# A change to a kernel

A Trainium2 kernel in raw Bass. Each change is traced through the code before it is run; then its result is given, and at the end why.

## The inputs

From the reference program:

~~~python
kernel_name = 'mk_conv_seq_d1_conv_nhwc192_r4_ff4c45'
~~~

The reference program's inputs, by name, type and shape:

~~~text
x: float32 [16, 56, 56, 48]
L0_conv_norm1_g: float32 [48]
L0_conv_norm1_b: float32 [48]
L0_conv_qkv_w: float32 [48, 144]
L0_conv_qkv_b: float32 [144]
L0_conv_rpb_table: float32 [169, 6]
L0_conv_proj_w: float32 [48, 48]
L0_conv_proj_b: float32 [48]
L0_conv_norm2_g: float32 [48]
L0_conv_norm2_b: float32 [48]
L0_conv_fc1_w: float32 [48, 192]
L0_conv_fc1_b: float32 [192]
L0_conv_fc2_w: float32 [192, 48]
L0_conv_fc2_b: float32 [48]
~~~

## The kernel

This version passes the check below. Parts that the changes do not touch are left out, as marked.

~~~python
import numpy as np
import concourse.bass as bass
from concourse import mybir
from contextlib import ExitStack
B, H, W, C = 16, 56, 56, 48
WS, SS, NH = 7, 3, 6
N = WS * WS
HD = C // NH
HID = 4 * C
NWX = W // WS
EPS = 1e-5
UW = 16
UNITS = B * (H // WS) * NWX // UW
EDGE = UNITS - UNITS // (H // WS)
TOK = UW * N
CH = 7
PT = TOK // CH
HALF = TOK // 2
PAIRS = UW // 2
G, HP = 2, 3
GP = 64
AP_ = GP + N
FULL = 128
# ... lines 24 to 29 stand in the diff
SX, SWT = 4096.0, 64.0
SQ = 16.0
SB = SQ * SQ
SM = 4096.0
SV = 64.0
SO = 256.0
LOGP = 8 * float(np.log(2.0))
WQ = 0
WK = FULL
WV = 2 * FULL
WF1 = WV + C
WF1B = WF1 + FULL
WP = WF1B + 2 * FULL
WCOLS = WP + C
HTOK = 4 * PT
GW = HTOK + FULL - PT
TLAG = 3
PLAG = 5
def exists(u):
    return not isinstance(u, int) or 0 <= u < UNITS
def done(u):
    return min(max(u + 1, 0), UNITS) if isinstance(u, int) else u + 1
def wait(engine, semaphore, value):
    if not (isinstance(value, int) and value <= 0):
        engine.wait_ge(semaphore, value)
def t_pair(t, slot):
    return (t - 1, slot - TLAG) if slot >= TLAG else (t - 2, slot - TLAG + PAIRS)
def v_pair(t, slot):
    return (t - 1, slot - PLAG) if slot >= PLAG else (t - 2, slot - PLAG + PAIRS)
def lin_at(t, k):
    if not isinstance(t, int):
        return 6 * t + 1 + k
    return (4 * done(t) + (min(k, 4) if exists(t + 1) else 0) + done(t - 4) + (1 if k > 4 and exists(t - 3) else 0)
            + done(t - 1) + (1 if k > 5 and exists(t) else 0))
def swin_block_kernel(nc, x, weights, gains, shifts, w2, b2, rpb, headrow_d, grow_d, maskt, ident, onescol, out):
    f32, f16 = mybir.dt.float32, mybir.dt.float16
    ALU, ACT, AX = mybir.AluOpType, mybir.ActivationFunctionType, mybir.AxisListType
    ctx = ExitStack()
    with ctx:
        def sb(name, shape, dt, within=ctx):
            return within.enter_context(nc.sbuf_tensor(name, shape, dt))
        def sem(name):
            return ctx.enter_context(nc.semaphore(name))
        xres = sb("xres", [PT, UNITS, CH * C], f32)
        nmean = sb("nmean", [PT, CH], f32)
        xc = [sb(f"xc{i}", [PT, CH, C], f32) for i in range(2)]
        sq = sb("sq", [PT, CH, C], f32)
        ssum = sb("ssum", [PT, CH], f32)
        sqsum = sb("sqsum", [PT, CH], f32)
        var = sb("var", [PT, CH], f32)
        rstd = sb("rstd", [PT, CH], f32)
        mhalf = sb("mhalf", [PT, CH], f32)
        xn = sb("xn", [PT, CH, C], f32)
        xtok = sb("xtok", [PT, CH, FULL], f16)
        wh = sb("wh", [HL, WCOLS], f16)
        wl = sb("wl", [HL, WCOLS], f16)
        w2h = sb("w2h", [128, 3, C], f16)
        w2l = sb("w2l", [128, 3, C], f16)
        b2t = sb("b2t", [PT, C], f32)
        idt = sb("idt", [FULL, FULL], f16)
        banks = [ctx.enter_context(nc.psum_tensor(f"bank{i}", [128, 512], f32)) for i in range(7)]
        psT = ctx.enter_context(nc.psum_tensor("psT", [128, 1024], f16))
        lin, sc, st, po = banks[0], banks[1:3], banks[3:5], banks[5:7]
        s_x = [sem(f"x_loaded{i}") for i in range(2)]
        s_const = sem("constants_loaded")
        s_prep = sem("weights_prepared")
        s_prep_p = sem("shift_products")
        s_link = sem("preparation_chain")
# ... lines 98 to 103 left out
        s_pow = sem("rstd_ready")
        s_xn = sem("normalized")
        s_xhi = sem("x_high_ready")
        s_xlo = sem("x_low_ready")
        s_xtp = sem("x_transposed")
        s_xT = sem("xT_ready")
        s_lin = sem("lin_full")
        s_linfree = sem("lin_free")
        s_high = sem("qk_high_ready")
# ... lines 113 to 119 stand in the diff
        s_mtp = sem("m_transposed")
        s_mT = sem("mT_ready")
        s_mrow = sem("m_rows_written")
        s_st = sem("tscores_full")
        s_exp = sem("probs_ready")
        s_pl = sem("probs_low_ready")
        s_pv = sem("pv_done")
        s_rsum = sem("rsum_ready")
# ... lines 128 to 130 left out
        s_otp = sem("o_transposed")
        s_OT = sem("OT_ready")
        s_pads = sem("mlp_pads_ready")
        s_h = sem("hidden_full")
        s_g = sem("gelu_ready")
        s_gl = sem("gelu_low_ready")
        s_x1b = sem("x1_with_bias")
# ... lines 138 to 144 stand in the diff
            nc.vector.tensor_reduce(ssum[:, :], x_of(u), AX.X, ALU.add).then_inc(s_sum, 1)
        def ln_mean(dve, n):
            dve.wait_ge(s_sum, n)
            nc.vector.tensor_scalar(nmean[:, :], ssum[:, :], -1.0 / C, None, ALU.mult).then_inc(s_mean, 1)
        def ln_centre(pool, u, par, n):
            wait(pool, s_xn, n - 2)
            pool.wait_ge(s_mean, n)
            nc.gpsimd.tensor_tensor(xc[par][:, :, :], x_of(u), nmean[:, :].unsqueeze(2).to_broadcast([PT, CH, C]),
                                    ALU.add).then_inc(s_xc, 1)
        def ln_square(act, par, n):
            wait(act, s_sqsum, n - 1)
            act.wait_ge(s_xc, n)
            nc.scalar.activation(sq[:, :, :], xc[par][:, :, :], ACT.Square).then_inc(s_sq, 1)
        def ln_sum_squares(dve, n):
            dve.wait_ge(s_sq, n)
            wait(dve, s_var, n - 1)
            nc.vector.tensor_reduce(sqsum[:, :], sq[:, :, :], AX.X, ALU.add).then_inc(s_sqsum, 1)
        def ln_variance(dve, n):
            dve.wait_ge(s_sqsum, n)
            nc.vector.tensor_scalar(var[:, :], sqsum[:, :], 1.0 / C, EPS, ALU.mult, ALU.add).then_inc(s_var, 1)
        def ln_rsqrt(pool, n):
            wait(pool, s_xn, n - 1)
            pool.wait_ge(s_var, n)
            nc.gpsimd.tensor_tensor(rstd[:, :], var[:, :], mhalf[:, :], ALU.pow).then_inc(s_pow, 1)
        def ln_scale(pool, par, n):
            wait(pool, s_xlo, n - 1)
            pool.wait_ge(s_pow, n + 1)
            nc.gpsimd.tensor_tensor(xn[:, :, :], xc[par][:, :, :], rstd[:, :].unsqueeze(2).to_broadcast([PT, CH, C]),
                                    ALU.mult).then_inc(s_xn, 1)
        def ln_high(act, n):
            act.wait_ge(s_xn, n)
            wait(act, s_xtp, n - 1)
            nc.scalar.activation(xtok[:, :, 0:C], xn[:, :, :], ACT.Copy, scale=SX).then_inc(s_xhi, 1)
        def ln_low(dve, n):
            dve.wait_ge(s_xhi, n)
            nc.vector.scalar_tensor_tensor(xtok[:, :, C:2 * C], xn[:, :, :], SX, xtok[:, :, 0:C],
                                           ALU.mult, ALU.subtract).then_inc(s_xlo, 1)
        def x_transposes(pe, n):
            pe.wait_ge(s_xlo, n)
            for c in range(CH):
                i = nc.tensor.transpose(psT[:, c * PT:(c + 1) * PT], xtok[:, c, :], idt[0:PT, 0:PT])
            i.then_inc(s_xtp, 1)
        actx = ExitStack()
        ctx.enter_context(actx)
# ... lines 189 to 194 stand in the diff
        rpb32 = sba("rpb32", [AP_, 2, COLS], f32)
        mask32 = sba("mask32", [AP_, 4, COLS], f32)
# ... lines 197 to 213 stand in the diff
        m16 = sba("m16", [AP_, FULL], f16)
        mT = sba("mT", [HP * UW, AP_], f16)
        p32 = [sba(f"p32_{i}", [AP_, 2, HP, N], f32) for i in range(4)]
        ph = [sba(f"ph{i}", [AP_, HP, 2, GP], f16) for i in range(4)]
        pl = [sba(f"pl{i}", [AP_, HP, 2, GP], f16) for i in range(4)]
        rsum = sba("rsum", [AP_, 2, 4 * HP * 2 * G], f32)
        on = sba("on", [AP_, PAIRS, C], f32)
        otok = sba("otok", [AP_, PAIRS, FULL], f16)
        OT = sba("OT", [HL, TOK + FULL - PT], f16)
        def v_src(w, g):
            return lin[w * GP:w * GP + N, 0:PAIRS * C].rearrange("p (a g d) -> p a g d", g=G, d=HD)[:, :, g, :]
        def v_dst(V, par, w, g):
            return V[par][g * GP:g * GP + N, w, :, :, g * CP:g * CP + HD].rearrange("p a h d -> p (a h) d")
# ... lines 227 to 242 left out
        def wrapped(u, late):
            return u >= EDGE if isinstance(u, int) else late
        block = actx.enter_context(nc.Block())
        @block.sync
        def _(sp):
            def load(u, par):
                wait(sp, s_x[par], 8 * (u - par))
# ... lines 250 to 271 stand in the diff
            nc.gpsimd.memset(mhalf[:, :], -0.5).then_inc(s_pow, 1)
            pool.wait_ge(s_pow, 1)
            def step(t, par, late):
                def low(u, p):
                    pool.wait_ge(s_exp, PAIRS * u + p + 1)
                    nc.gpsimd.tensor_tensor(pl[p % 4][:, :, :, 0:N].rearrange("p a w n -> p w a n"), p32[p % 4][:, :, :, :],
                                            ph[p % 4][:, :, :, 0:N].rearrange("p a w n -> p w a n"),
                                            ALU.subtract).then_inc(s_pl, 1)
                for s in range(PAIRS):
                    u, p = t_pair(t, s)
                    if exists(u):
                        low(u, p)
                    if exists(t + 2):
                        if s == 1:
                            ln_centre(pool, t + 2, par, t + 3)
                        if s == 3:
# ... lines 288 to 307 stand in the diff
        @block.scalar
# ... lines 309 to 319 stand in the diff
                    for w in range(2):
                        for g in range(G):
                            i = nc.scalar.activation(v_dst(Vh, par, w, g), v_src(w, g), ACT.Copy, scale=SV / (SX * SWT))
                    i.then_inc(s_vhigh, 1)
                def exp(u, p):
                    act.wait_ge(s_st, PAIRS * u + p + 1)
                    wait(act, s_pv, PAIRS * u + p - 3)
                    src = st[p % 2][0:AP_, 0:2 * COLS].rearrange("p (w a n) -> p w a n", w=2, n=N)
                    nc.scalar.activation(ph[p % 4][:, :, :, 0:N].rearrange("p a w n -> p w a n"), src, ACT.Exp,
                                         scale=1.0 / SB)
                    nc.scalar.activation(p32[p % 4][:, :, :, :], src, ACT.Exp, scale=1.0 / SB).then_inc(s_exp, 1)
                for s in range(PAIRS):
# ... lines 332 to 337 left out
                    u, p = t_pair(t, s)
                    if exists(u):
                        exp(u, p)
                    if exists(t - 3) and s == 1:
                        act.wait_ge(s_otp, done(t - 3))
                        nc.scalar.activation(OT[:, 0:TOK].rearrange("p (w n) -> p w n", n=N),
                                             psT[0:HL, :].rearrange("p (w n) -> p w n", n=GP)[:, :, 0:N],
# ... lines 345 to 355 stand in the diff
                    if exists(t + 2) and s == 7:
                        act.wait_ge(s_xtp, done(t + 2))
                        nc.scalar.activation(xT[par][:, :, 0:N], psT[0:HL, 0:TOK].rearrange("p (w n) -> p w n", n=N),
                                             ACT.Copy).then_inc(s_xT, 1)
            def prepare():
                act.wait_ge(s_prep, 1)
            attention_phase(act, step, prepare)
        @block.tensor
        def _(pe):
            pe.wait_ge(s_const, NCONST)
            nc.tensor.matmul(banks[0][0:HL, 0:WF1], shift[:, 0, :], w32[0:C, 0:WF1], start=True, stop=True).then_inc(s_prep_p, 1)
            nc.tensor.matmul(banks[1][0:HL, 0:WP - WF1], shift[:, 1, :], w32[0:C, WF1:WP], start=True, stop=True)\
              .then_inc(s_prep_p, 1)
            def step(t, par, late):
                def lin_free(k):
                    wait(pe, s_linfree, lin_at(t, k))
                def qk_piece(j):
                    col = (WK, WQ)[j // 2]
                    if j == 0:
                        pe.wait_ge(s_xT, done(t + 1))
                    lin_free(j)
                    tok = xT[1 - par][:, 8 * (j % 2):8 * (j % 2) + 8, 0:N]
                    nc.tensor.matmul(lin[:, 0:HALF], wh[:, col:col + FULL], tok, start=True, stop=False)
                    nc.tensor.matmul(lin[:, 0:HALF], wl[:, col:col + FULL], tok, start=False, stop=True).then_inc(s_lin, 1)
                def v_piece():
                    lin_free(5)
                    for p in range(PAIRS):
                        tok = xT[par][:, 2 * p:2 * p + 2, :].rearrange("p w n -> p (w n)")
                        dst = lin[:, p * C:(p + 1) * C]
                        nc.tensor.matmul(dst, tok, wh[:, WV:WV + C], start=True, stop=False)
                        i = nc.tensor.matmul(dst, tok, wl[:, WV:WV + C], start=False, stop=True)
                    i.then_inc(s_lin, 1)
                def bias_pair(bank, table, in_last_strip, p, start):
                    kind = 2 * in_last_strip
                    if p % 4 == 3:
                        src = table[:, kind:kind + 2, :]
                    else:
                        src = table[:, kind:kind + 1, :].to_broadcast([AP_, 2, COLS])
                    nc.tensor.matmul(bank[:, 0:2 * COLS].rearrange("p (w n) -> p w n", w=2), idt[0:AP_, :], src,
                                     start=start, stop=False, skip_group_check=True)
# ... lines 396 to 422 stand in the diff
                    if p == 0:
                        pe.wait_ge(s_linfree, lin_at(t, 0))
                    if p % 4 == 0:
                        wait(pe, s_norm, 2 * (u - 1) + p // 4 + 1)
                    for hp in range(HP):
                        at = (p % 4 * HP + hp) * 2 * G * CP
                        dst = po[p // 4][:, at:at + 2 * G * CP].rearrange("p (w n) -> p w n", w=2)
                        for k, (pr, v) in enumerate(((ph, Vh), (ph, Vl), (pl, Vh))):
                            i = nc.tensor.matmul(dst, pr[p % 4][:, hp, :, :].rearrange("p w n -> p (w n)"),
                                                 v[upar][:, :, p, hp, :], start=(k == 0), stop=(k == 2))
                    i.then_inc(s_pv, 1)
                for s in range(PAIRS):
# ... lines 435 to 437 left out
                    if s + 1 < PAIRS and exists(t):
                        scores(t, par, s + 1)
                    if s + 1 == PAIRS and exists(t + 1):
                        scores(t + 1, 1 - par, 0)
                    if exists(t - 1) and s == 0:
                        pe.wait_ge(s_m16, done(t - 1))
                        pe.wait_ge(s_xT, done(t + 1))
                        nc.tensor.transpose(psT[:, 0:AP_], m16[:, :], idt[0:AP_, 0:AP_]).then_inc(s_mtp, 1)
                    if exists(t - 3) and s == 1:
                        pe.wait_ge(s_olo, done(t - 3))
                        pe.wait_ge(s_mT, done(t - 1))
                        for k in range(PAIRS):
                            i = nc.tensor.transpose(psT[:, k * FULL:k * FULL + AP_], otok[:, k, :], idt[0:AP_, 0:AP_])
# ... lines 451 to 456 left out
                    if exists(t - 3) and s == 4:
                        pe.wait_ge(s_OT, done(t - 3))
                        lin_free(4)
                        for c in range(CH):
                            tok = OT[:, c * PT:c * PT + FULL]
                            dst = lin[:, c * C:(c + 1) * C]
                            nc.tensor.matmul(dst, tok, wh[:, WP:WP + C], start=True, stop=False)
                            i = nc.tensor.matmul(dst, tok, wl[:, WP:WP + C], start=False, stop=True)
# ... lines 465 to 467 left out
                    if exists(t + 2) and s == 7:
                        wait(pe, s_mT, done(t - 1))
                        wait(pe, s_OT, done(t - 3))
                        x_transposes(pe, t + 3)
            def prepare():
                pe.wait_ge(s_prep, 1)
            attention_phase(pe, step, prepare)
        @block.vector
        def _(dve):
            chain = [0]
            def link(i):
# ... lines 479 to 486 stand in the diff
            nc.vector.memset(xtok[:, :, HL:FULL], 0.0)
            nc.vector.memset(otok[:, :, 2 * C:HL], SO)
            nc.vector.memset(otok[:, :, HL:FULL], 0.0)
            nc.vector.memset(on[:, :, :], 0.0)
            nc.vector.memset(OT[:, TOK:TOK + FULL - PT], 0.0)
            for k in (*ph, *pl):
                nc.vector.memset(k[:, :, :, N:GP], 1.0)
            nc.vector.memset(m16[:, :], 0.0)
            flat = "p w n -> p (w n)"
# ... lines 496 to 511 stand in the diff
                    for w in range(2):
                        for g in range(G):
# ... lines 514 to 521 stand in the diff
                        wait(dve, s_m16, done(t - 1))
                    nc.vector.tensor_reduce(rowmax[:, 2 * p:2 * p + 2, :],
                                            sc[p % 2][0:AP_, 0:2 * COLS].rearrange("p (a n) -> p a n", n=N),
                                            AX.X, ALU.max).then_inc(s_max, 1)
                def invert_sums(b):
                    dve.wait_ge(s_pv, PAIRS * (t - 2) + 4 * b + 4)
                    sums = po[b][0:AP_, 0:4 * HP * 2 * G * CP].rearrange("p (a d) -> p a d", d=CP)[:, :, HD]
                    nc.vector.reciprocal(rsum[:, b, :], sums).then_inc(s_rsum, 1)
                def normalize(b):
                    dve.wait_ge(s_rsum, 2 * (t - 2) + b + 1)
                    for w in range(2):
                        r = slice(w * GP, w * GP + N)
                        o = po[b][r, 0:4 * HP * 2 * G * CP].rearrange("p (a w g d) -> p a w g d", w=2, g=G, d=CP)[:, :, w, :, :]
                        dst = on[r, 4 * b:4 * b + 4, :].rearrange("p a (h g d) -> p (a h) g d", g=G, d=HD)
                        rs = rsum[r, b, :].rearrange("p (a w g) -> p a w g", w=2, g=G)[:, :, w, :]
                        i = nc.vector.tensor_tensor(dst, o[:, :, :, 0:HD], rs.unsqueeze(3).to_broadcast([N, 4 * HP, G, HD]),
                                                    ALU.mult)
                    i.then_inc(s_norm, 1)
                for s in range(PAIRS):
# ... lines 541 to 547 left out
                    if exists(t):
                        rmax(s)
                    if exists(t + 2) and s == 0:
                        ln_mean(dve, t + 3)
                    if exists(t + 2) and s == 3:
                        ln_variance(dve, t + 3)
                    if exists(t + 1):
                        if s == 1 or s == 2:
# ... lines 556 to 571 stand in the diff
                        nc.vector.tensor_copy(mT[:, :], psT[0:HP * UW, 0:AP_]).then_inc(s_mT, 1)
                    if exists(t - 2) and s == 2:
                        normalize(0)
                    if exists(t - 3) and s == 5:
                        dve.wait_ge(s_lin, lin_at(t, 4) + 1)
                        y = lin[0:PT, 0:CH * C].rearrange("p (c n) -> p c n", n=C)
                        nc.vector.scalar_tensor_tensor(x_of(t - 3), y, 1.0 / (SO * SWT), x_of(t - 3),
# ... lines 579 to 591 stand in the diff
                        v_low()
                    if exists(t) and s == 7:
                        dve.wait_ge(s_max, PAIRS * done(t))
                        nc.vector.tensor_scalar(m16[:, 0:HP * UW].rearrange("p (a w) -> p a w", a=HP),
                                                rowmax[:, :, :].rearrange("p w a -> p a w"), -1.0 / SM, LOGP * SB / SM,
                                                ALU.mult, ALU.add).then_inc(s_m16, 1)
                    if exists(t - 2) and s == 7:
                        dve.wait_ge(s_ohi, done(t - 2))
                        nc.vector.tensor_tensor(otok[:, :, C:2 * C], on[:, :, :], otok[:, :, 0:C],
                                                ALU.subtract).then_inc(s_olo, 1)
            def prepare():
                dve.wait_ge(s_const, NCONST)
                dve.wait_ge(s_prep_p, 2)
                row = w32[2 * C:HL, :]
                link(nc.vector.tensor_tensor(row[:, 0:WF1], row[:, 0:WF1], banks[0][2 * C:HL, 0:WF1], ALU.add))
                link(nc.vector.tensor_tensor(row[:, WF1:WP], row[:, WF1:WP], banks[1][2 * C:HL, 0:WP - WF1], ALU.add))
# ... lines 608 to 616 stand in the diff
                for k, (hi, lo) in enumerate(((bs_h, None), (bt_h, bt_l))):
                    for a in range(4):
                        both = p32[a][:, 0, :, :].rearrange(f)
                        link(nc.vector.tensor_tensor(both, mask32[:, a, :], rpb32[:, k, :], ALU.add))
                        link(nc.vector.tensor_scalar(hi[:, a, :], both, SB, None, ALU.mult))
                        if lo is not None:
                            link(nc.vector.scalar_tensor_tensor(lo[:, a, :], both, SB, hi[:, a, :], ALU.mult, ALU.subtract))
                nc.vector.memset(rowmax[:, :, :], 0.0).then_inc(s_prep, 1)
            attention_phase(dve, step, prepare)
        actx.close()
        hT = [sb(f"hT{i}", [HL, TOK], f16) for i in range(2)]
        gel = sb("gel", [128, 3, HTOK], f32)
        gh = [sb(f"gh{i}", [128, 3, GW], f16) for i in range(2)]
        gl = [sb(f"gl{i}", [128, 3, GW], f16) for i in range(2)]
        ybuf = [sb(f"ybuf{i}", [PT, CH * C], f32) for i in range(2)]
# ... lines 632 to 639 left out
        block = ctx.enter_context(nc.Block())
        @block.sync
        def _(sp):
            def step(t, par):
                if exists(t - 1):
                    sp.wait_ge(s_yo, done(t - 1))
                    sp.dma_start(out[bass.ds(t - 1, 1), :, :].rearrange("u p n -> p (u n)"),
                                 ybuf[1 - par][:, :]).then_inc(s_store[1 - par], 16)
            mlp_phase(sp, step)
            for par in range(2):
                sp.wait_ge(s_store[par], 16 * UNITS // 2)
        @block.gpsimd
        def _(pool):
            def step(t, par):
# ... lines 654 to 659 left out
                if exists(t + 4):
                    nc.gpsimd.tensor_tensor(x_of(t + 4), x_of(t + 4), b2t[:, :].unsqueeze(1).to_broadcast([PT, CH, C]),
                                            ALU.add).then_inc(s_x1b, 1)
            mlp_phase(pool, step)
        @block.scalar
        def _(act):
            def step(t, par):
                def gelu(k):
                    act.wait_ge(s_h, 3 * t + k + 1)
                    wait(act, s_gl, 3 * (t - 1) + k + 1)
                    hb = banks[3 * par + k]
                    cols = HTOK if k == 0 else 3 * PT
                    if k == 0:
                        wait(act, s_y, t - 1)
                    for dst in (gh[par], gel):
                        i = nc.scalar.activation(dst[:, k, 0:cols], hb[:, 0:cols], ACT.Gelu, scale=1.0 / (SX * SWT))
                        if k == 2:
                            i = nc.scalar.activation(dst[0:64, k, cols:HTOK], hb[0:64, cols:HTOK], ACT.Gelu,
                                                     scale=1.0 / (SX * SWT))
# ... lines 679 to 686 left out
                if exists(t + 1):
                    act.wait_ge(s_xtp, n - 3)
                    nc.scalar.activation(hT[1 - par][:, :], psT[0:HL, 0:TOK], ACT.Copy).then_inc(s_xT, 1)
# ... lines 690 to 696 left out
        @block.tensor
        def _(pe):
            def step(t, par):
                if exists(t):
                    pe.wait_ge(s_xT, t + 1 + UNITS)
                    wait(pe, s_g, 3 * (t - 1))
                    for k in range(2):
                        lo, hi = (0, HTOK) if k == 0 else (HTOK, TOK)
                        dst = banks[3 * par + k][:, 0:hi - lo]
                        nc.tensor.matmul(dst, wh[:, WF1:WF1 + FULL], hT[par][:, lo:hi], start=True, stop=False)
                        nc.tensor.matmul(dst, wl[:, WF1:WF1 + FULL], hT[par][:, lo:hi], start=False, stop=True).then_inc(s_h, 1)
                    for k in range(2):
                        lo, hi = (0, HTOK) if k == 0 else (HTOK, TOK)
                        col = WF1B + k * FULL
                        for m, wt in enumerate((wh, wl)):
                            i = nc.tensor.matmul(banks[3 * par + 2][:, 0:hi - lo], wt[:, col:col + FULL], hT[par][:, lo:hi],
                                                 start=(k == 0 and m == 0), stop=(k == 1 and m == 1), skip_group_check=True)
                    i.then_inc(s_h, 1)
                if exists(t - 1):
                    pe.wait_ge(s_gl, 3 * t)
                    wait(pe, s_yo, t - 1)
                    for c in range(CH):
                        k, at = c // 4, (c % 4) * PT
                        dst = banks[6][:, c * C:(c + 1) * C]
                        terms = [(a[1 - par], r, wt, j) for r, j in ((k, 0), (2, 1 + k))
                                 for a, wt in ((gh, w2h), (gh, w2l), (gl, w2h))]
                        for m, (a, r, wt, j) in enumerate(terms):
                            i = nc.tensor.matmul(dst, a[:, r, at:at + FULL], wt[:, j, :], start=(m == 0), stop=(m == 5))
# ... lines 725 to 729 left out
        @block.vector
        def _(dve):
            nc.vector.memset(gel[64:128, 2, 3 * PT:HTOK], 0.0)
# ... lines 733 to 735 left out
            def step(t, par):
                def split(k):
                    dve.wait_ge(s_g, 3 * t + k + 1)
                    cols = 3 * PT if k == 1 else HTOK
                    nc.vector.tensor_tensor(gl[par][:, k, 0:cols], gel[:, k, 0:cols], gh[par][:, k, 0:cols],
                                            ALU.subtract).then_inc(s_gl, 1)
# ... lines 742 to 758 left out
                if exists(t - 1):
                    dve.wait_ge(s_y, done(t - 1))
                    dve.wait_ge(s_x1b, done(t - 1))
                    wait(dve, s_store[1 - par], 8 * (t - 1 - (1 - par)))
                    nc.vector.scalar_tensor_tensor(ybuf[1 - par][:, :].rearrange("p (c n) -> p c n", n=C),
                                                   banks[6][0:PT, 0:CH * C].rearrange("p (c n) -> p c n", n=C),
                                                   1.0 / SWT, x_of(t - 1), ALU.mult, ALU.add).then_inc(s_yo, 1)
            mlp_phase(dve, step)
def _windows(x):
    x = np.roll(x, (-SS, -SS), axis=(1, 2)).reshape(B, H // WS, WS, NWX, WS, C)
    x = x.transpose(1, 0, 3, 2, 4, 5).reshape(UNITS, CH, PT, C)
    return np.ascontiguousarray(x.transpose(0, 2, 1, 3)).reshape(UNITS, PT, CH * C)
def _image(y):
    y = y.reshape(UNITS, PT, CH, C).transpose(0, 2, 1, 3).reshape(H // WS, B, NWX, WS, WS, C)
    y = y.transpose(1, 0, 3, 2, 4, 5).reshape(B, H, W, C)
    return np.ascontiguousarray(np.roll(y, (SS, SS), axis=(1, 2)))
def _weights(qkv_w, qkv_b, proj_w, proj_b, fc1_w, fc1_b):
# ... lines 776 to 778 left out
    w = np.zeros((HL, WCOLS), np.float32)
    for k, at in enumerate((WQ, WK)):
        cols = qkv[:, k * C:(k + 1) * C].reshape(HL, HP, G, HD)
        for quadrant in range(4):
            c = at + quadrant * KQ
            w[:, c:c + KD] = cols[:, :, quadrant % 2, :].reshape(HL, KD)
    w[2 * C, WK + MROW:WK + MROW + G] = SM / SQ
    w[:, WV:WV + C] = qkv[:, 2 * C:3 * C]
# ... lines 787 to 789 left out
    w[:, WF1B + FULL + 64:WF1B + 2 * FULL] = fc1[:, 128:HID]
    w[:, WP:WP + C] = stack(proj_w, proj_b)
    return w
def _position_bias(table):
    i = np.arange(N)
    r, c = i // WS, i % WS
    at = (r[:, None] - r[None, :] + WS - 1) * (2 * WS - 1) + (c[:, None] - c[None, :] + WS - 1)
    out = np.zeros((AP_, 2, HP, N), np.float32)
    for g in range(G):
        for hp in range(HP):
            m = table[:, 2 * hp + g][at]
            out[g * GP:g * GP + N, 0, hp] = m
            out[g * GP:g * GP + N, 1, hp] = m.T
    return out.reshape(AP_, 2, COLS)
def _window_mask():
    out = np.zeros((AP_, 4, HP, N), np.float32)
    i = np.arange(N)
    for kind in range(4):
        row = (i // WS >= WS - SS) if kind // 2 else np.zeros(N, bool)
        col = (i % WS >= WS - SS) if kind % 2 else np.zeros(N, bool)
        region = 2 * row + col
        m = np.where(region[:, None] != region[None, :], -100.0, 0.0)
        for g in range(G):
            out[g * GP:g * GP + N, kind] = m[:, None, :]
    return out.reshape(AP_, 4, COLS)
def kernel(**inputs):
# ... lines 816 to 818 left out
    shifts = np.zeros((C, 2, HL), np.float32)
    shifts[:, 0, 2 * C] = p["norm1_b"]
    shifts[:, 1, 2 * C] = p["norm2_b"]
    gains = np.stack([np.concatenate([p[k]] * 2) for k in ("norm1_g", "norm2_g")], axis=1)
    headrow = np.zeros((FULL, HP), np.float32)
    grow = np.zeros((FULL, G), np.float32)
    for quadrant in range(4):
        for hp in range(HP):
# ... lines 827 to 830 left out
    w2 = np.zeros((128, 3, C), np.float32)
# ... lines 832 to 834 left out
    onescol = np.zeros((2, AP_, 2, PAIRS, HP, G, CP), np.float16)
# ... lines 836 to 858 left out
~~~

## The check

Each version is built for the chip and then run in the instruction-level simulator with its race detector on. The run must end, and the outputs must be finite and agree with the reference within bounds. A version can fail by a data race, a semaphore race, a deadlock, NaN or inf, wrong values, a read of memory that it has not written, or a refusal by the build. The simulator fills memory that was never written with NaN and refuses most reads of bytes that still belong to an earlier tile.

## Change 1, to the kernel above

~~~diff
--- before.py
+++ after.py
@@ -24,6 +24,10 @@
 KQ = 32
 KD = HP * HD
 MROW = KQ + KD
+HEADS = HP * G
+LOW = 66
+ROWS = LOW + HD * HEADS
+TROW = ROWS
 HL = 2 * C + 1
 COLS = HP * N
 CP = HD + 1
@@ -113,7 +117,9 @@
         s_vhigh = sem("v_high_ready")
         s_sb = sem("score_operands_ready")
         s_tb = sem("tscore_operands_ready")
-        s_qbh = sem("q_low_blocks_ready")
+        s_qg = sem("q_blocks_ready")
+        s_kg = sem("k_blocks_ready")
+        s_vz = sem("v_blocks_cleared")
         s_s = sem("scores_full")
         s_max = sem("rowmax_ready")
         s_m16 = sem("m16_ready")
@@ -138,7 +144,7 @@
         s_y = sem("y_full")
         s_yo = sem("y_ready")
         s_store = [sem(f"stored{i}") for i in range(2)]
-        NCONST = 16 * 14
+        NCONST = 16 * 10
         def x_of(u):
             return xres[:, bass.ds(u, 1), :].rearrange("p u (c n) -> p (u c) n", n=C)
         def ln_sum(dve, u):
@@ -189,6 +195,7 @@
         def sba(name, shape, dt):
             return sb(name, shape, dt, actx)
         w32 = sba("w32", [HL, WCOLS], f32)
+        wqk = sba("wqk", [HL, 2, FULL], f32)
         gain = sba("gain", [2 * C, 2], f32)
         shift = sba("shift", [C, 2, HL], f32)
         w2f = sba("w2f", [128, 3, C], f32)
@@ -197,17 +204,16 @@
         bs_h = sba("bs_h", [AP_, 4, COLS], f16)
         bt_h = sba("bt_h", [AP_, 4, COLS], f16)
         bt_l = sba("bt_l", [AP_, 4, COLS], f16)
-        headrow = sba("headrow", [FULL, HP], f32)
+        lorow = sba("lorow", [FULL, 1], f32)
         grow = sba("grow", [FULL, G], f32)
         xT = [sba(f"xT{i}", [HL, UW, GP], f16) for i in range(2)]
-        QA = [sba(f"QA{i}", [FULL, UW, N], f16) for i in range(2)]
-        KA = [sba(f"KA{i}", [FULL, UW, N], f16) for i in range(2)]
-        QB = [sba(f"QB{i}", [FULL, UW, N], f16) for i in range(2)]
+        QAB = [sba(f"QAB{i}", [FULL, 2, UW, GP], f16) for i in range(2)]
+        KA = [sba(f"KA{i}", [FULL, UW, GP], f16) for i in range(2)]
+        KM = sba("KM", [FULL, UW, N], f16)
         QAg = [sba(f"QAg{i}", [FULL, UW, G, GP], f16) for i in range(2)]
-        KAh = [sba(f"KAh{i}", [FULL, HP, UW, N], f16) for i in range(2)]
+        KAh = [sba(f"KAh{i}", [FULL, HP, UW, GP], f16) for i in range(2)]
         KAg = [sba(f"KAg{i}", [FULL, UW, G, GP], f16) for i in range(2)]
-        QAh = [sba(f"QAh{i}", [FULL, HP, UW, N], f16) for i in range(2)]
-        QBh = [sba(f"QBh{i}", [FULL, HP, UW, N], f16) for i in range(2)]
+        Qh = [sba(f"Qh{i}", [FULL, 2, HP, UW, GP], f16) for i in range(2)]
         Vh = [sba(f"Vh{i}", [AP_, 2, PAIRS, HP, G * CP], f16) for i in range(2)]
         Vl = [sba(f"Vl{i}", [AP_, 2, PAIRS, HP, G * CP], f16) for i in range(2)]
         rowmax = sba("rowmax", [AP_, UW, HP], f32)
@@ -250,22 +256,32 @@
                 sp.dma_start(xres[:, bass.ds(u, 1), :], x[bass.ds(u, 1), :, :].rearrange("u p n -> p u n")).then_inc(s_x[par], 16)
             for u in range(2):
                 load(u, u % 2)
-            for dst, src in ((w32, weights), (gain, gains), (shift, shifts), (w2f, w2), (b2t, b2), (rpb32, rpb),
-                             (mask32, maskt), (idt, ident), (headrow, headrow_d), (grow, grow_d), (Vh[0], onescol[0]),
-                             (Vh[1], onescol[0]), (Vl[0], onescol[1]), (Vl[1], onescol[1])):
-                sp.dma_start(dst[:], src).then_inc(s_const, 16)
+            for dst, src in ((w32, weights), (gain, gains), (shift, shifts), (idt, ident),  (w2f, w2), (b2t, b2),
+                             (rpb32[0:PT], rpb[0:PT]), (rpb32[PT:AP_], rpb[PT:AP_]),
+                             (mask32[0:PT], maskt[0:PT]), (mask32[PT:AP_], maskt[PT:AP_])):
+                sp.dma_start(dst[:] if dst in (w32, gain, shift, idt, w2f, b2t) else dst, src).then_inc(s_const, 16)
             load(2, 0)
             def step(t, par, late):
+                new = 1 - par
                 if exists(t + 5) and not late:
                     load(t + 5, 1 - par)
                 if isinstance(t, int) and t == EDGE + 1:
                     load(t + 6, par)
                 if exists(t - 1):
                     sp.wait_ge(s_mT, done(t - 1))
-                    sp.wait_ge(s_qbh, done(t - 1))
                     for g in range(G):
-                        sp.dma_start(QBh[1 - par][MROW + g:MROW + g + 1, :, :, :].rearrange("o a w n -> o (a w) n"),
+                        sp.dma_start(Qh[new][TROW + g:TROW + g + 1, 1, :, :, 0:N].rearrange("o a w n -> o (a w) n"),
                                      mT[:, g * GP:g * GP + N]).then_inc(s_mrow, 16)
+                if exists(t + 1):
+                    sp.wait_ge(s_linfree, lin_at(t, 1) + 1)
+                    for hp in range(HP):
+                        sp.dma_start(KAh[new][hp:ROWS:HP, hp, :, :], KA[new][hp:ROWS:HP, :, :]).then_inc(s_sb, 16)
+                if exists(t):
+                    wait(sp, s_st, PAIRS * done(t - 2))
+                    if not exists(t + 1):
+                        sp.wait_ge(s_linfree, lin_at(t - 1, 3) + 1)
+                    for hp in range(HP):
+                        sp.dma_start(Qh[par][hp:ROWS:HP, :, hp, :, :], QAB[par][hp:ROWS:HP, :, :, :]).then_inc(s_tb, 16)
             attention_phase(sp, step, None)
         @block.gpsimd
         def _(pool):
@@ -288,20 +304,6 @@
                             ln_rsqrt(pool, t + 3)
                         if s == 4:
                             ln_scale(pool, par, t + 3)
-                    if exists(t) and s >= 5:
-                        hp = s - 5
-                        dst, src = QBh[par][:, hp, :, :], QB[par]
-                        lo = 0
-                        if hp == 0:
-                            pool.wait_ge(s_linfree, lin_at(t, 0))
-                            nc.gpsimd.tensor_tensor(dst[:, 0, :], src[:, 0, :], headrow[:, 0:1].to_broadcast([FULL, N]),
-                                                    ALU.mult)
-                            lo = 1
-                        i = nc.gpsimd.tensor_scalar(dst[:, lo:UW, :].rearrange("p w n -> p (w n)"),
-                                                    src[:, lo:UW, :].rearrange("p w n -> p (w n)"),
-                                                    headrow[:, hp:hp + 1], 1.0, ALU.mult, ALU.mult)
-                        if hp == HP - 1:
-                            i.then_inc(s_qbh, 1)
             def prepare():
                 pool.wait_ge(s_prep, 1)
             attention_phase(pool, step, prepare)
@@ -309,11 +311,19 @@
         def _(act):
             def step(t, par, late):
                 def qk_high(j):
-                    dst = (KA, QA)[j // 2][1 - par][:, 8 * (j % 2):8 * (j % 2) + 8, :].rearrange("p w n -> p (w n)")
+                    new, piece = 1 - par, slice(8 * (j % 2), 8 * (j % 2) + 8)
+                    src = lin[:, 0:HALF].rearrange("p (w n) -> p w n", n=N)
                     act.wait_ge(s_lin, lin_at(t, j) + 1)
-                    if j == 0:
-                        wait(act, s_tb, 4 * done(t - 1))
-                    nc.scalar.activation(dst, lin[:, 0:HALF], ACT.Copy, scale=SQ / (SX * SWT)).then_inc(s_high, 1)
+                    if j < 2:
+                        wait(act, s_linfree, lin_at(t - 1, j) + 1 if exists(t) else 0)
+                        nc.scalar.activation(KM[:, piece, :], src, ACT.Copy, scale=lorow[:, 0:1]).then_inc(s_high, 1)
+                    else:
+                        if j == 2:
+                            wait(act, s_qg, done(t))
+                            wait(act, s_tb, 16 * HP * done(t - 1))
+                            wait(act, s_sb, 16 * HP * done(t - 1))
+                        nc.scalar.activation(QAB[new][:, 0, piece, 0:N], src, ACT.Copy,
+                                             scale=SQ / (SX * SWT)).then_inc(s_high, 1)
                 def v_high():
                     act.wait_ge(s_lin, lin_at(t, 5) + 1)
                     wait(act, s_pv, PAIRS * done(t - 2))
@@ -345,11 +355,6 @@
                                              ACT.Copy).then_inc(s_OT, 1)
                     if exists(t + 2) and s == 2:
                         ln_square(act, par, t + 3)
-                    if exists(t) and s in (3, 4):
-                        if s == 3:
-                            wait(act, s_st, PAIRS * done(t - 2))
-                        nc.scalar.activation(QAh[par][:, s - 2, :, :], QA[par][:, :, :], ACT.Copy,
-                                             scale=headrow[:, s - 2:s - 1]).then_inc(s_tb, 1)
                     if exists(t - 2) and s == 6:
                         act.wait_ge(s_norm, 2 * done(t - 2))
                         nc.scalar.activation(otok[:, :, 0:C], on[:, :, :], ACT.Copy).then_inc(s_ohi, 1)
@@ -396,27 +401,29 @@
                 def scores(u, upar, p):
                     bank = sc[p % 2]
                     if p == 0:
-                        pe.wait_ge(s_sb, done(u))
+                        pe.wait_ge(s_sb, 16 * HP * done(u))
+                        pe.wait_ge(s_qg, done(u))
                     wait(pe, s_max, PAIRS * u + p - 1)
                     bias_pair(bank, bs_h, wrapped(u, late), p, True)
                     for w in range(2):
                         i = nc.tensor.matmul(bank[:, w * COLS:(w + 1) * COLS],
                                              QAg[upar][:, 2 * p + w, :, :].rearrange("p g n -> p (g n)"),
-                                             KAh[upar][:, :, 2 * p + w, :], start=False, stop=True, skip_group_check=True)
+                                             KAh[upar][:, :, 2 * p + w, 0:N], start=False, stop=True, skip_group_check=True)
                     i.then_inc(s_s, 1)
                 def t_scores(u, upar, p):
                     bank = st[p % 2]
                     if p == 0:
-                        pe.wait_ge(s_tb, 4 * done(u))
+                        pe.wait_ge(s_tb, 16 * HP * done(u))
+                        pe.wait_ge(s_kg, done(u))
                         pe.wait_ge(s_mrow, 16 * G * done(u))
                     wait(pe, s_exp, PAIRS * u + p - 1)
                     bias_pair(bank, bt_h, wrapped(u, late), p, True)
                     bias_pair(bank, bt_l, wrapped(u, late), p, False)
                     for w in range(2):
-                        for q in (QAh, QBh):
+                        for level in range(2):
                             i = nc.tensor.matmul(bank[:, w * COLS:(w + 1) * COLS],
                                                  KAg[upar][:, 2 * p + w, :, :].rearrange("p g n -> p (g n)"),
-                                                 q[upar][:, :, 2 * p + w, :], start=False, stop=True, skip_group_check=True)
+                                                 Qh[upar][:, level, :, 2 * p + w, 0:N], start=False, stop=True, skip_group_check=True)
                     i.then_inc(s_st, 1)
                 def pv(u, upar, p):
                     pe.wait_ge(s_pl, PAIRS * u + p + 1)
@@ -479,8 +486,19 @@
                 chain[0] += 1
                 i.then_inc(s_link, 1)
                 dve.wait_ge(s_link, chain[0])
-            for k in (*QAg, *KAg):
+            for k in (*QAB, *QAg, *KAh, *KAg):
                 nc.vector.memset(k[:, :, :, :], 0.0)
+            for k in KA:
+                nc.vector.memset(k[:, :, :], 0.0)
+            for k in Qh:
+                nc.vector.memset(k[:, :, :, :, :], 0.0)
+            for k in (*Vh, *Vl):
+                i = nc.vector.memset(k[:, :, :, :, :], 0.0)
+            i.then_inc(s_vz, 1)
+            dve.wait_ge(s_vz, 1)
+            for k in Vh:
+                for g in range(G):
+                    nc.vector.memset(k[g * GP:g * GP + N, :, :, :, g * CP + HD], SV / SO)
             for k in xT:
                 nc.vector.memset(k[:, :, :], 0.0)
             nc.vector.memset(xtok[:, :, 2 * C:HL], SX)
@@ -496,16 +514,21 @@
             def step(t, par, late):
                 new = 1 - par
                 def k_low(j):
+                    piece = slice(8 * j, 8 * j + 8)
                     dve.wait_ge(s_high, 4 * done(t) + j + 1)
-                    part = KA[new][GP:FULL, 8 * j:8 * j + 8, :].rearrange(flat)
-                    nc.vector.scalar_tensor_tensor(part, lin[GP:FULL, 0:HALF], SQ / (SX * SWT), part,
-                                                   ALU.mult, ALU.subtract).then_inc(s_linfree, 1)
+                    if j == 0:
+                        wait(dve, s_kg, done(t - 1))
+                        wait(dve, s_tb, 16 * HP * done(t - 1))
+                        wait(dve, s_sb, 16 * HP * done(t - 1))
+                    nc.vector.scalar_tensor_tensor(KA[new][:, piece, 0:N], lin[:, 0:HALF].rearrange("p (w n) -> p w n", n=N),
+                                                   SQ / (SX * SWT), KM[:, piece, :], ALU.mult,
+                                                   ALU.subtract).then_inc(s_linfree, 1)
                 def q_low(j):
+                    piece = slice(8 * j, 8 * j + 8)
                     dve.wait_ge(s_high, 4 * done(t) + j + 3)
-                    if j == 0:
-                        wait(dve, s_qbh, done(t - 1))
-                    nc.vector.scalar_tensor_tensor(QB[new][:, 8 * j:8 * j + 8, :].rearrange(flat), lin[:, 0:HALF],
-                                                   SQ / (SX * SWT), QA[new][:, 8 * j:8 * j + 8, :].rearrange(flat),
+                    nc.vector.scalar_tensor_tensor(QAB[new][:, 1, piece, 0:N],
+                                                   lin[:, 0:HALF].rearrange("p (w n) -> p w n", n=N),
+                                                   SQ / (SX * SWT), QAB[new][:, 0, piece, 0:N],
                                                    ALU.mult, ALU.subtract).then_inc(s_linfree, 1)
                 def v_low():
                     dve.wait_ge(s_vhigh, done(t))
@@ -514,8 +537,8 @@
                             i = nc.vector.scalar_tensor_tensor(v_dst(Vl, par, w, g), v_src(w, g), SV / (SX * SWT),
                                                                v_dst(Vh, par, w, g), ALU.mult, ALU.subtract)
                     i.then_inc(s_linfree, 1)
-                def blocks(dst, src, rows, k):
-                    return nc.vector.tensor_scalar(dst, src[:, :, :], rows[:, k:k + 1], None, ALU.mult)
+                def block(dst, src, g):
+                    return nc.vector.tensor_scalar(dst[:, :, g, 0:N + 1], src[:, :, 0:N + 1], grow[:, g:g + 1], None, ALU.mult)
                 def rmax(p):
                     dve.wait_ge(s_s, PAIRS * t + p + 1)
                     if p == 0:
@@ -556,16 +579,12 @@
                             k_low(s - 1)
                         if s == 3 or s == 4:
                             q_low(s - 3)
-                        if s == 3:
-                            dve.wait_ge(s_linfree, lin_at(t, 1) + 1)
-                            for hp in (0, 1):
-                                blocks(KAh[new][:, hp, :, :], KA[new], headrow, hp)
                         if s == 4:
-                            blocks(KAh[new][:, 2, :, :], KA[new], headrow, 2)
+                            wait(dve, s_s, PAIRS * done(t - 1))
                             dve.wait_ge(s_high, 4 * done(t + 1))
                             for g in range(G):
-                                i = blocks(QAg[new][:, :, g, 0:N], QA[new], grow, g)
-                            i.then_inc(s_sb, 1)
+                                i = block(QAg[new], QAB[new][:, 0], g)
+                            i.then_inc(s_qg, 1)
                     if exists(t - 1) and s == 0:
                         dve.wait_ge(s_mtp, done(t - 1))
                         wait(dve, s_mrow, 16 * G * done(t - 2))
@@ -579,13 +598,12 @@
                                                        ALU.mult, ALU.add).then_inc(s_linfree, 1)
                     if exists(t) and s == 5:
                         wait(dve, s_st, PAIRS * done(t - 2))
+                        dve.wait_ge(s_linfree, lin_at(t - 1, 1) + 1)
                         for g in range(G):
-                            i = blocks(KAg[par][:, :, g, 0:N], KA[par], grow, g)
-                        i.then_inc(s_tb, 1)
+                            i = block(KAg[par], KA[par], g)
+                        i.then_inc(s_kg, 1)
                     if exists(t - 2) and s == 6:
                         normalize(1)
-                    if exists(t) and s == 6:
-                        blocks(QAh[par][:, 0, :, :], QA[par], headrow, 0).then_inc(s_tb, 1)
                     if exists(t + 2) and s == 7:
                         ln_low(dve, t + 3)
                     if exists(t) and s == 7:
@@ -608,9 +626,26 @@
                 link(nc.vector.tensor_scalar(w32[0:2 * C, 0:WF1], w32[0:2 * C, 0:WF1], gain[:, 0:1], None, ALU.mult))
                 link(nc.vector.tensor_scalar(w32[0:2 * C, WF1:WP], w32[0:2 * C, WF1:WP], gain[:, 1:2], None, ALU.mult))
                 link(nc.vector.tensor_scalar(w32[:, WQ:WQ + FULL], w32[:, WQ:WQ + FULL], float(HD ** -0.5), None, ALU.mult))
-                link(nc.vector.tensor_scalar(wh[:, :], w32[:, :], SWT, None, ALU.mult))
-                link(nc.vector.scalar_tensor_tensor(wl[:, :], w32[:, :], SWT, wh[:, :], ALU.mult, ALU.subtract))
+                nc.vector.memset(wqk[:, :, :], 0.0)
+                link(nc.vector.memset(wqk[2 * C:HL, 1, TROW:TROW + G], SM / SQ))
+                for j in range(HEADS):
+                    at = j % G * KQ + j % HP * HD
+                    for half in range(2):
+                        first = half * LOW + j
+                        i = nc.vector.tensor_copy(wqk[:, :, first:first + HEADS * (HD - 1) + 1:HEADS],
+                                                  w32[:, WQ:WV].rearrange("p (a n) -> p a n", a=2)[:, :, at:at + HD])
+                link(i)
+                link(nc.vector.tensor_scalar(wh[:, WQ:WV], wqk[:, :, :].rearrange("p a n -> p (a n)"), SWT, None, ALU.mult))
+                link(nc.vector.scalar_tensor_tensor(wl[:, WQ:WV], wqk[:, :, :].rearrange("p a n -> p (a n)"), SWT, wh[:, WQ:WV],
+                                                    ALU.mult, ALU.subtract))
+                link(nc.vector.tensor_scalar(wh[:, WV:WCOLS], w32[:, WV:WCOLS], SWT, None, ALU.mult))
+                link(nc.vector.scalar_tensor_tensor(wl[:, WV:WCOLS], w32[:, WV:WCOLS], SWT, wh[:, WV:WCOLS],
+                                                    ALU.mult, ALU.subtract))
                 link(nc.vector.tensor_scalar(w2h[:, :, :], w2f[:, :, :], SWT, None, ALU.mult))
+                link(nc.vector.tensor_reduce(lorow[:, :], idt[:, LOW:ROWS], AX.X, ALU.add))
+                link(nc.vector.tensor_scalar(lorow[:, :], lorow[:, :], SQ / (SX * SWT), None, ALU.mult))
+                for g in range(G):
+                    nc.vector.tensor_reduce(grow[:, g:g + 1], idt[:, g:FULL:G], AX.X, ALU.add)
                 f = "p a n -> p (a n)"
                 link(nc.vector.scalar_tensor_tensor(w2l[:, :, :].rearrange(f), w2f[:, :, :].rearrange(f), SWT,
                                                     w2h[:, :, :].rearrange(f), ALU.mult, ALU.subtract))
~~~

### Trace

1. The diff in order.
- Constants: HEADS=6, LOW=66, ROWS=66+48=114, TROW=114.
- Semaphores: `s_qbh` goes; `s_qg`, `s_kg`, `s_vz` arrive; NCONST falls from 16*14 to 16*10.
- Buffers: `wqk`, `lorow`, `QAB`, `KM`, `Qh` arrive, and `KA`/`KAh` widen to GP=64. `headrow`, `QA`, `QB`, `QAh`, `QBh` go.
- sync: ten constant DMAs; `mT` rows go to `Qh`; DMAs fill `KAh` (`s_sb`) and `Qh` (`s_tb`).
- gpsimd: the QBh blocks are removed.
- scalar: `qk_high` writes `KM` or `QAB`; the QAh copies are removed.
- tensor: new waits and operands in `scores` and `t_scores`.
- vector: start memsets, `k_low`, `q_low`, `block`, and the weight preparation through `wqk`.

2. Constant count: w32, gain, shift, idt, w2f, b2t are six, plus four pieces of rpb32 and mask32, making ten. With PT=112 and AP_=113, the pieces 0:112 and 112:113 cover both tables. `grow` and `Vh`/`Vl` are no longer loaded, but `tensor_reduce(grow...)` and the memsets write them before `s_prep`. Closed.

3. Space. The tensors outside attention: xres 86016, xc 2688, sq 1344, xn 1344, small ones about 192, xtok 1792, wh and wl 2944, w2h and w2l 576, b2t 192, idt 256, in all about 97344. The attention tensors with the new sizes (QAB 8192, KA 4096, KM 1568, QAg and KAg 16384, KAh 12288, Qh 24576, wqk 1024) come to about 107600. The total is near 204950 bytes per partition against about 212,800. It fits with about 8 KB spare.

4. Row layout. Head j goes to rows j+6d and 66+j+6d. Since 66 divides by 2 and by 3, r%2 gives g=j%2 and r%3 gives hp=j%3. The DMA rows `hp:ROWS:HP` take 38 rows per hp. Rows 48 to 65 are zero. Rows 114 and 115 get the weight SM/SQ on the K side, and `grow` splits them by parity; `mT` arrives at `TROW + g`, level 1. `KM` is zero outside rows 66 to 113, so `KA` is high in rows 0 to 47 and low in rows 66 to 113. The values agree with the intended high/low split. The largest copied slice ends at 71+43=114, inside 128. Closed.

5. Is KM overwritten while `k_low` reads it? `wait(act, s_linfree, lin_at(t - 1, j) + 1 ...)` counts the previous `k_low(j)`. For t=-1 there is none. Closed.

6. Is KA[new] overwritten early? At step t it held unit t-1. `k_low(0)` waits s_kg t, s_tb 48t and s_sb 48t, covering the DVE block and both DMA families. QAB level 0 has the same s_tb wait and `s_qg`. Closed.

7. Does the KAh DMA overtake PE? For unit t+1 the sync queue waits `lin_at(t, 1) + 1`, made by `k_low(1)` at s=2, behind `rmax(0)` of unit t. That needs scores of unit t, issued after all scores of t-1. It also means s_sb had reached 48(t+1) before the next three DMAs are issued, so no s_sb count mixes. Closed.

8. Do s_tb counts mix? In a middle step, say t=20, sync waits on `k_low(1)`, and `k_low(0)` waited s_tb 480*2=960=48*20, so unit 19's DMAs have landed before unit 20's are issued. UNITS is 64. At t=63 `exists(t+1)` is false: sync waits s_mT 63, `s_linfree` at `lin_at(62, 3)+1` and s_st 8*62. Act and DVE in step 62 waited only s_tb 48*62. `t_scores` waits s_tb only at p==0, so s_st 8*62 shows unit 61's rows, not unit 62's. Unit 63's three DMAs may therefore be issued with unit 62's in flight, and PE's wait for 48*63 can be met by either. The Trainium skill's DMA page warns of exactly this with a shared semaphore. It is a possible semaphore race, at t=63. The slot of `t_scores` stands in omitted lines, but the gate on s_st is printed.

9. Qh rows: the mrow write for unit t-1 at step t follows sync's own earlier wait s_st 8*done(t-3), so the last readers of that slot are done. The rows 114 and 115 are disjoint from the block DMAs. Closed.

10. Cycles: sync at step t needs mT (DVE s=0), `k_low(1)` (s=2) and t_scores(t-2,7), all earlier than what waits for its results (`t_scores(t-1,0)` on mrow, `k_low(0)` of step t+1). No cycle appears.

11. Start memsets on DVE. `Vh` and `Vl` are cleared, `i.then_inc(s_vz, 1)` and `dve.wait_ge(s_vz, 1)` follow, then the 0.25 column is written. The overlapping writes are separated by a semaphore. Start partitions 0 and 64 are legal.

12. Preparation on DVE:
`nc.vector.memset(wqk[:, :, :], 0.0)`
`link(nc.vector.memset(wqk[2 * C:HL, 1, TROW:TROW + G], SM / SQ))`
The first has no increment and no wait after it. The second writes partition 96, half 1, columns 114 and 115, bytes the first also writes. The wait in `link` comes after the second memset, so it orders both against the copies, not against one another.

13. Does queue order alone close it? The kernel guards hazards within one engine by semaphores: `ln_rsqrt` has Pool wait `s_xn`, which Pool itself increments, before overwriting `rstd`; `ln_sum_squares` has DVE wait `s_var`, its own, before overwriting `sqsum`; step 11 does the same for two memsets. The Trainium skill says the DVE DRAIN is not a data-visibility fence and does not make a same-engine read after write safe; on write after write it does not say. Its held rule concerns start quadrants: an output starting in quadrant 3 after one in quadrant 0 is held on silicon. That is a model of the chip, not a semaphore order. So by semaphores the two writes are unordered, on every schedule.

14. The neighbours: the twelve copies into wqk touch disjoint columns, follow the linked memset and end in `link(i)`. `lorow` is linked between its two writes. The `grow` reductions write separate columns. These close.

15. Weighing. Values, space and the middle-step waits hold. The pair of overlapping `wqk` memsets is met first, in preparation, and is the same on every schedule. The s_tb mixing at t=63 comes second. The forecast is a data race on `wqk`, with a semaphore race as the next candidate. What could still save the version is a detector that takes DVE write order from its queue.

Verdict before the run: it fails with a data race (chance of passing: 27 in 100).

### Result

The version failed with a data race.

~~~text
RaceCondition: Single-core race (core 0)
WRITE(wqk) without proper synchronization with prior op WRITE(wqk) which is DVE instruction #48, but this WRITE is only synchronized with DVE instructions through #47.
Prior Instruction I-4983 : DVE Memset wait:S[preparation_chain]>=5 out=[dt.float32@wqk_set:[[256, 97], [1, 256]]] mode=Const constant=0 
Current Instruction I-4984 : DVE Memset out=[dt.float32@wqk_set+24818:[[256, 1], [1, 2]]] mode=Const constant=1132462080  update:S[preparation_chain]++1
~~~

## Trying a fix

Step 12 found this: I-4983, DVE #48, clears `wqk`, and I-4984 writes two columns of it, ordered only through #47. The first memset needs its own `link`. Step 8's `s_tb` mixing at t=63 is mended too, by waiting for unit 62's DMAs.

~~~diff
--- before.py
+++ after.py
@@ -281,4 +281,5 @@
                     if not exists(t + 1):
                         sp.wait_ge(s_linfree, lin_at(t - 1, 3) + 1)
+                        sp.wait_ge(s_tb, 16 * HP * done(t - 1))
                     for hp in range(HP):
                         sp.dma_start(Qh[par][hp:ROWS:HP, :, hp, :, :], QAB[par][hp:ROWS:HP, :, :, :]).then_inc(s_tb, 16)
@@ -627,5 +628,5 @@
                 link(nc.vector.tensor_scalar(w32[0:2 * C, WF1:WP], w32[0:2 * C, WF1:WP], gain[:, 1:2], None, ALU.mult))
                 link(nc.vector.tensor_scalar(w32[:, WQ:WQ + FULL], w32[:, WQ:WQ + FULL], float(HD ** -0.5), None, ALU.mult))
-                nc.vector.memset(wqk[:, :, :], 0.0)
+                link(nc.vector.memset(wqk[:, :, :], 0.0))
                 link(nc.vector.memset(wqk[2 * C:HL, 1, TROW:TROW + G], SM / SQ))
                 for j in range(HEADS):
~~~

`link` makes DVE wait for the clearing memset before the two-column write; its count comes from `chain[0]`, so later links shift by themselves. At t=63 sync waits for `s_tb` 48*63, which its own earlier DMAs supply, so no cycle arises. Neither line takes space. What remains is a fault in the main loop that the early stop hid; the counts and buffer reuse recounted there close. Chance of passing: 80 in 100.

The patched version passed the check.

The run confirms that the two orders together pass the check; the patched version was not run on a chip. It does not show what the `s_tb` wait adds, because no run had the `link` without that wait. The patch cures the reported fault: DVE now waits for the clear. It also keeps sync from issuing unit 63's block DMAs until those of unit 62 have landed. The fault in the main loop that the try named as what remains did not show in the run.

## Why change 1 failed

The deciding rule comes from the message: the checker wants proper synchronization between two overlapping DVE writes, a wait that covers the first or an explicit drain, and queue order is not enough. Before the change there was no `wqk`, and the preparation's scalings of `w32` each stood in their own `link`.

On a chip the Trainium skill's held rule applies. The clear starts in quadrant 0 and the second write at partition 96, quadrant 3, so the second starts only after every earlier Vector instruction has finished. By that model, which the skill says no vendor document describes, only the checker objects (not run on a chip).

The trace in hindsight. Step 12 found the pair, and step 13 gave the deciding reason, that no semaphore orders the two writes; both hold. Step 13's clause that nothing is said on write after write is wrong: the held rule, which the step names next, covers a write whose output starts in another quadrant than the last one. The total of step 3 recounts to 204918 bytes (the six small tensors take 168, not 192), about 8 KB under about 208 KiB.

Step 8's second fault, mixed `s_tb` counts when unit 63's DMAs are issued, was not reached by the failing run. By the printed waits it likely stands in the failing version: unit 63's increments are ordered neither after PE's wait for 48*63 nor after unit 62's increments. The slot of `t_scores` is left out. The patched version makes unit 63's increments come after unit 62's.

To carry over. When two writes on the DVE queue overlap, check that before the second one DVE waits, directly or through other engines' waits, for an increment of the first, or of a later compute instruction of that queue, as the wait for `s_vz` does for the four clears of `Vh` and `Vl`, or runs an explicit drain; a wait after the second write does not order the two.
